# A change to a kernel

A Trainium2 kernel in raw Bass. Each change is traced through the code before it is run; then its result is given, and at the end why.

## The inputs

The reference program's inputs, by name, type and shape:

~~~text
x: float32 [1, 2048, 256]
ctx_1024: float32 [1, 1601, 256]
_lenS2: int32 [1]
L0_xattn_ln_g: float32 [256]
L0_xattn_ln_b: float32 [256]
L0_xattn_Wq: float32 [256, 1024]
L0_xattn_bq: float32 [1024]
L0_xattn_Wk: float32 [256, 1024]
L0_xattn_bk: float32 [1024]
L0_xattn_Wv: float32 [256, 1024]
L0_xattn_bv: float32 [1024]
L0_xattn_Wo: float32 [1024, 256]
L0_xattn_bo: float32 [256]
L0_ffn_gate_w: float32 [8, 256]
L0_ffn_w1: float32 [8, 512, 256]
L0_ffn_w2: float32 [8, 256, 512]
L0_ffn_w3: float32 [8, 512, 256]
~~~

## The kernel

This version passes the check below. Parts that the changes do not touch are left out, as marked.

~~~python
from contextlib import ExitStack
import concourse.bass as bass
from concourse import mybir
P = 128
F32 = mybir.dt.float32
BF16 = mybir.dt.bfloat16
I32 = mybir.dt.int32
U32 = mybir.dt.uint32
ALU = mybir.AluOpType
ACT = mybir.ActivationFunctionType
AX_X = mybir.AxisListType.X
S, D, H, HD = 2048, 256, 16, 64
L = 1601
E, FF = 8, 512
EPS = 1e-5
DT = D // P
KT = -(-L // P)
LP = KT * P
ST = S // P
PAIRS = H // 2
QC = 512
CH = S // QC
QT = QC // P
VW = 2 * HD + 1
BLOCKS = 2 * CH
LAG = 2
PRING = 4
QK_UNITS = 8
FT = FF // P
WC = 2 * DT * FF + FT * D
# ... lines 31 to 38 stand in the diff
        self.gsize = [2] * (kt // 2) + [1] * (kt % 2)
        self.groups = len(self.gsize)
# ... lines 41 to 62 left out
    def parts_of(self, s):
        i, m = divmod(s, self.groups)
        ahead, at = (2, m - self.groups + 2) if m >= self.groups - 2 else (1, m + 2)
# ... lines 66 to 80 left out
    def unit_block(self, u):
        kind, c = divmod(u, 4)
        n = (QC, self.kc)[kind]
        return kind, slice(c * n, (c + 1) * n), n
def for_key_count(engine, length, program):
    count = engine.value_load(length)
    def choose(plans):
        if len(plans) == 1:
            program(Plan(plans[0]))
            return
        with engine.If(count <= plans[0] * P):
            program(Plan(plans[0]))
        with engine.Else():
            choose(plans[1:])
    choose(KEY_TILES)
def need(eng, sem, index, per, count, least=0):
    if isinstance(index, int):
        if per * index + count > 0:
            eng.wait_ge(sem, per * index + count)
    else:
        assert per * least + count > 0
        eng.wait_ge(sem, index * per + count)
def hi_half(ap):
# ... lines 104 to 110 stand in the diff
        def maker(stack):
            def sb(name, shape, dt=F32):
                return stack.enter_context(nc.sbuf_tensor(name, shape, dt))
            def pb(name, shape, dt=F32):
                return stack.enter_context(nc.psum_tensor(name, shape, dt))
            return sb, pb
        sb, _ = maker(whole)
        cst = sb("cst", [P, 2 * P + KT + E + E * E + ST + MT])
        zeroed = sem("slots_zeroed")
        zeros = sb("zeros", [P, RW])
        ident_b = sb("ident_b", [P, P], BF16)
# ... lines 122 to 126 left out
        rank8 = cst[:, P + KT:P + KT + 8]
        with ExitStack() as upto_attend:
            sb, _ = maker(upto_attend)
            XH = sb("XH", [P, DT, S], BF16)
            XL = sb("XL", [P, DT, S], BF16)
            CHI = sb("CHI", [P, DT, LP], BF16)
            CLO = sb("CLO", [P, DT, LP], BF16)
# ... lines 134 to 146 left out
def prepare(nc, sem, maker, have):
    x, ctx_in, length, g, b = (have[k] for k in ("x", "ctx_in", "length", "g", "b"))
    rope, keypos, consts, cst = (have[k] for k in ("rope", "keypos", "consts", "cst"))
    zeros = have["zeros"]
# ... lines 151 to 154 left out
    XH, XL, CHI, CLO, ropeq, ropek, invalid, validc, ident_b, eps_col, ident = (have[k] for k in (
        "XH", "XL", "CHI", "CLO", "ropeq", "ropek", "invalid", "validc", "ident_b", "eps_col", "ident"))
    NT = KT + ST
    with ExitStack() as ctx:
        sb, pb = maker(ctx)
# ... lines 160 to 169 left out
        groups = [(r, t, min(t + GN, z)) for r, (a, z) in enumerate(rounds) for t in range(a, z, GN)]
# ... lines 171 to 210 left out
        with nc.Block() as block:
# ... lines 212 to 225 left out
            def _(act):
# ... lines 227 to 237 left out
                def scale(n):
                    hi, lo, d, t, k, at = turns[n]
# ... lines 240 to 243 left out
                def high(n):
                    hi, lo, d, t, k, at = turns[n]
# ... lines 246 to 374 left out
def attend(nc, sem, maker, have):
    XH, XL, CHI, CLO, ropeq, ropek, invalid, validc, ident_b = (have[k] for k in (
        "XH", "XL", "CHI", "CLO", "ropeq", "ropek", "invalid", "validc", "ident_b"))
# ... lines 378 to 382 left out
    x_slots, zeros, zeroed = (have[k] for k in ("x_slots", "zeros", "zeroed"))
    with ExitStack() as ctx:
        sb, pb = maker(ctx)
# ... lines 386 to 440 left out
        with nc.Block() as block:
# ... lines 442 to 640 left out
            def _(dve):
                def program(pl):
# ... lines 643 to 691 left out
                    def slot(p, s, last):
# ... lines 693 to 740 left out
            def _(pool):
                def program(pl):
# ... lines 743 to 745 left out
                    def sines(pair, u, least=0):
                        kind, cols, n = pl.unit_block(u)
# ... lines 748 to 750 left out
                    def sums(pair, u, least=0):
                        kind, cols, n = pl.unit_block(u)
# ... lines 753 to 756 left out
                    def qk_lo(pair, u, least=0):
                        kind, cols, n = pl.unit_block(u)
# ... lines 759 to 761 left out
                    def low(p, s):
                        g = pl.gsize[s % pl.groups]
                        need(pool, exp_done, p, BLOCKS * pl.kt, pl.tiles_of(s)[-1][0] + 1 + 2)
                        pool.tensor_tensor(prob_lo[:, s % PRING, 0:g, :], prob[:, s % PRING, 0:g, :],
                                           hi_half(prob[:, s % PRING, 0:g, :])[:, :, 1::2], ALU.subtract).then_inc(lo_pool, 1)
# ... lines 767 to 773 left out
                    def output(p, i):
                        need(pool, rden_made, p, BLOCKS, i + 1)
                        need(pool, o_stored[i % 2], p, 16 * BLOCKS // 2, 16 * (i // 2 + 1))
                        pool.tensor_tensor(o_out[:, i % 2, :, :], o_raw[:, i % 2, :, 0:HD], rden[:, i % 2, :].unsqueeze(2).to_broadcast([P, QT, HD]),
                                           ALU.mult).then_inc(o_made, 1)
                    def slot(p, s, last):
# ... lines 780 to 793 left out
                    pool.sem_inc(o_made, 2)
# ... lines 795 to 809 left out
            def _(sp):
                def program(pl):
                    def swap(pair, u, least=0):
                        kind, cols, n = pl.unit_block(u)
# ... lines 814 to 818 left out
                    def load_q(pair, a):
                        need(sp, qk_lo_made, pair, QK_UNITS, 4, 0 if isinstance(pair, int) else 1)
                        r = slice(a * HD, (a + 1) * HD)
# ... lines 822 to 824 left out
                    def load_k(pair, a):
                        need(sp, qk_lo_made, pair, QK_UNITS, 8, 0 if isinstance(pair, int) else 1)
                        n = pl.kt * P
                        r = slice(a * HD, (a + 1) * HD)
                        sp.dma_start(K1[a][0:HD, 0:n], next_hi[1][r, 0:n]).then_inc(k_loaded[a], 16)
                        sp.dma_start(K1[a][HD:P, 0:n], next_lo[1][r, 0:n]).then_inc(k_loaded[a], 16)
                        sp.dma_start(K2[a][0:HD, 0:n], next_hi[1][r, 0:n]).then_inc(k_loaded[a], 16)
# ... lines 832 to 841 stand in the diff
                        rows = o_dram[c * QC:(c + 1) * QC, :].rearrange("(t p) d -> p t d", p=P)
                        sp.dma_start(rows[:, :, bass.ds(p * P + a * HD, HD)], o_out[:, i % 2, :, :]).then_inc(o_stored[i % 2], 16)
                    def pair(p, last):
# ... lines 845 to 861 stand in the diff
                            load_q(p + 1, 1)
                            load_k(p + 1, 1)
                            load_v(p + 1, 1)
                    for i in range(2):
                        sp.sem_inc(o_stored[i], 16)
# ... lines 867 to 874 left out
                    for i in range(2):
                        sp.wait_ge(o_stored[i], 16 + 16 * PAIRS * BLOCKS // 2)
                for_key_count(sp, length, program)
def experts(nc, sem, maker, have):
    x, gate, w_exp, o_dram, out, wo_hi, wo_lo, bob = (have[k] for k in (
        "x", "gate", "w_exp", "o_dram", "out", "wo_hi", "wo_lo", "bob"))
    ident, ident_b, eps_col, rank8, cst, x_slots, zeroed = (have[k] for k in (
        "ident", "ident_b", "eps_col", "rank8", "cst", "x_slots", "zeroed"))
    with ExitStack() as both:
        sb, _ = maker(both)
        x1 = sb("x1", [P, ST, D])
        yrows = sb("yrows", [P, ST, RW])
# ... lines 887 to 900 stand in the diff
    J = H * HD // P
    with ExitStack() as ctx:
        sb, pb = maker(ctx)
# ... lines 904 to 916 left out
        wp = [pb(f"wp{i}", [P, 512]) for i in range(2)]
        yt = pb("yt", [P, 4, P])
        gp = pb("gp", [P, 512])
        o_loaded = [sem("o_loaded0"), sem("o_loaded1")]
        x_in_loaded = [sem(f"x_in_loaded{c}") for c in range(CH)]
# ... lines 922 to 924 left out
        wp_ready, x1_made, st_made, mv_made, sd_made, rs_made, nm_made = (sem(n) for n in (
            "wp_ready", "x1_made", "st_made", "mv_made", "sd_made", "rs_made", "nm_made"))
        yt_ready, yf_made, y_hi_made, y_lo_made, gp_ready, gp_read = (sem(n) for n in (
# ... lines 928 to 933 stand in the diff
        with nc.Block() as block:
            @block.sync
            def _(sp):
# ... lines 937 to 940 left out
                for c in range(CH):
                    sp.wait_ge(x1_made, QT * (c + 1))
                    sp.dma_start(out[0, c * QC:(c + 1) * QC, :].rearrange("(t p) d -> p t d", p=P),
                                 x1[:, c * QT:(c + 1) * QT, :]).then_inc(x1_stored, 16)
            @block.scalar
            def _(act):
                def load_x(c):
                    act.dma_start(x1[:, c * QT:(c + 1) * QT, :],
                                  x[0, c * QC:(c + 1) * QC, :].rearrange("(t p) d -> p t d", p=P)).then_inc(x_in_loaded[c], 16)
                load_x(0)
# ... lines 951 to 956 stand in the diff
                    t = step
# ... lines 958 to 962 left out
                    t = step - 2
# ... lines 964 to 966 left out
                    t = step - 4
                    if 0 <= t < ST:
# ... lines 969 to 972 left out
                        act.activation(yrows[:, t, 0:D].bitcast(BF16)[:, 0:D], normed[:, t % 2, :], ACT.Copy).then_inc(y_hi_made, 1)
                    n = step
                    if n < 2 * E:
                        act.wait_ge(we_loaded[n % WS], 16 * (n // WS + 1))
                        act.activation(half(we_hi, n), we32[:, n % WS, :], ACT.Copy).then_inc(we_hi_made, 1)
                        if n + 2 < 2 * E:
                            if n + 2 >= WS:
                                act.wait_ge(we_lo_made, n + 3 - WS)
# ... lines 981 to 988 stand in the diff
                        pool.wait_ge(we_hi_made, n + 1)
                        pool.tensor_tensor(half(we_lo, n), we32[:, n % WS, :], half(we_hi, n), ALU.subtract).then_inc(we_lo_made, 1)
                    t = step - 4
# ... lines 992 to 1001 stand in the diff
                        if t % QT == 0:
                            dve.wait_ge(x_in_loaded[t // QT], 16)
                        dve.tensor_tensor(x1[:, t, :], x1[:, t, :], bob[:], ALU.add).then_inc(bias_added, 1)
                        dve.wait_ge(bias_added, t + 1)
                        dve.wait_ge(wp_ready, t + 1)
                        dve.tensor_tensor(x1[:, t, :], wp[t % 2][:, 0:D], x1[:, t, :], ALU.add).then_inc(x1_made, 1)
                        dve.wait_ge(x1_made, t + 1)
                        dve.bn_stats(stats[:, t % 2, :], x1[:, t, :]).then_inc(st_made, 1)
                        dve.wait_ge(st_made, t + 1)
                        dve.bn_aggr(mv[:, t % 2, :], stats[:, t % 2, :]).then_inc(mv_made, 1)
                    t = step
                    if t < ST:
                        dve.wait_ge(oh_made, t + 1)
                        dve.tensor_tensor(OL[:, t % 2, :, :], ot[t % 2][:].rearrange("p b k c -> p (b k) c"), OH[:, t % 2, :, :],
                                          ALU.subtract).then_inc(ol_made, 1)
                    t = step - 3
                    if 0 <= t < ST:
                        dve.wait_ge(sd_made, t + 1)
                        dve.reciprocal(rstd[:, t % 2:t % 2 + 1], std[:, t % 2:t % 2 + 1]).then_inc(rs_made, 1)
                        dve.wait_ge(rs_made, t + 1)
                        if t >= 2:
                            dve.wait_ge(yt_ready, t - 1)
# ... lines 1024 to 1035 stand in the diff
                        pe.wait_ge(o_loaded[t % 2], 16 * (t // 2 + 1))
# ... lines 1037 to 1041 left out
                    t = step - 1
                    if 0 <= t < ST:
                        pe.wait_ge(ol_made, t + 1)
                        if t >= 2:
                            pe.wait_ge(x1_made, t - 1)
                        steps = [(z, w, j) for j in range(J) for z, w in ((OH, wo_hi), (OH, wo_lo), (OL, wo_hi))]
# ... lines 1048 to 1053 stand in the diff
                        if t >= 1:
# ... lines 1055 to 1058 left out
                    t = step - 5
                    if 0 <= t < ST:
                        pe.wait_ge(yf_made, t + 1)
                        if t == 0:
# ... lines 1063 to 1105 stand in the diff
        hid = sb("hid", [P, 2, FF])
        hid_lo = sb("hid_lo", [P, 2, FF], BF16)
        hT = sb("hT", [P, 2, 2, FT, P], BF16)
        y_out = sb("y_out", [P, TURN, D])
        p1 = pb("p1", [P, FF])
        p3 = pb("p3", [P, FF])
# ... lines 1112 to 1121 stand in the diff
        xt_ready, xt_made = sem("xt_ready"), sem("xt_made")
# ... lines 1123 to 1127 left out
        ht_hi_made, ht_lo_made = sem("ht_hi_made"), sem("ht_lo_made")
# ... lines 1129 to 1135 stand in the diff
        with nc.Block() as block:
            @block.sync
            def _(sp):
                def load(i, q=0):
                    if not isinstance(q, int) or i >= TURN:
                        need(sp, xt_ready, q, TURN, i - TURN + 1)
# ... lines 1142 to 1152 stand in the diff
                    load(i)
                body(turn, sp)
            @block.scalar
            def _(act):
# ... lines 1157 to 1160 left out
                def results(i, q=0):
# ... lines 1162 to 1166 left out
                    act.activation(y_out[:, i % TURN, :], py[i % 2][:, 0:D], ACT.Identity,
                                   scale=x_in[:, i % TURN, D + 1:D + 2]).then_inc(y_made, 1)
                def turn(q, tiles_, last):
                    for j in tiles_:
                        silu(j, q)
# ... lines 1172 to 1179 stand in the diff
            @block.gpsimd
            def _(pool):
                def store(i):
                    pool.wait_ge(x_tile[i % TURN], 16 * (i // TURN + 1))
                    pool.wait_ge(y_made, i + 1 + 2)
                    if i >= 1:
                        pool.wait_ge(y_stored[(i - 1) % TURN], 16 * ((i - 1) // TURN + 1))
# ... lines 1187 to 1275 stand in the diff
                def hidden(i, q=0):
                    need(dve, silu_made, q, TURN, i + 1)
                    need(dve, up3_ready, q, TURN, i + 1)
                    dve.tensor_tensor(hid[:, i % 2, :], act_s[:, i % 2, :], p3[:], ALU.mult).then_inc(hid_made, 1)
                def low(i, q=0):
                    need(dve, hid_made, q, TURN, i + 1 + 1)
                    dve.tensor_tensor(hid_lo[:, i % 2, :], hid[:, i % 2, :], hi_half(hid[:, i % 2, :])[:, 1::2],
                                      ALU.subtract).then_inc(hid_lo_made, 1)
# ... lines 1284 to 1287 left out
                def turn(q, tiles_, last):
                    for j in tiles_:
                        turn_low(j - 1, q)
                        hidden(j, q)
                        if not last or j + 1 < tiles_.stop:
                            turn_x(j + 1, q)
# ... lines 1294 to 1305 stand in the diff
                low(0)
                body(turn, dve)
                turn_low(MT - 1)
            @block.tensor
            def _(pe):
                def turn_x(i, q=0):
                    need(pe, x_tile[i % TURN], q, 16, 16 * (i // TURN + 1))
                    need(pe, xt_made, q, TURN, i)
                    for h in range(2):
                        for d in range(DT):
                            ins = pe.transpose(pxt[:, h, d, :], x_in[:, i % TURN, :].bitcast(BF16)[:, (h * DT + d) * P:(h * DT + d + 1) * P], ident_b[:])
                    ins.then_inc(xt_ready, 1)
                def up(expert, which, i, q=0):
# ... lines 1319 to 1324 left out
                    for n, (h, w, d) in enumerate(steps):
                        at = which * W3 + d * FF
# ... lines 1327 to 1339 left out
                def down(expert, i, q=0):
# ... lines 1341 to 1343 left out
                    for f in range(FT):
                        for n, (h, w) in enumerate(((0, we_hi), (0, we_lo), (1, we_hi))):
                            at = W2 + f * D
# ... lines 1347 to 1350 left out
                def turn(q, tiles_, last):
                    def owner_of(j):
                        return pe.value_load(owner[0:1, bass.ds(q * TURN + j, 1)], min_val=0, max_val=E - 1)
                    before, mine = owner_of(0), owner_of(1)
                    for j in tiles_:
                        up(mine, 0, j, q)
                        turn_hidden(j - 1, q)
                        up(mine, 1, j, q)
                        if not last or j + 1 < tiles_.stop:
                            turn_x(j + 1, q)
                        down(before, j - 1, q)
# ... lines 1362 to 1375 stand in the diff
                up(first, 0, 0)
# ... lines 1377 to 1379 left out
                turn_hidden(MT - 1)
                down(pe.value_load(owner[0:1, MT - 1:MT], min_val=0, max_val=E - 1), MT - 1)
# ... lines 1382 to 1424 left out
~~~

## The check

Each version is built for the chip and then run in the instruction-level simulator with its race detector on. The run must end, and the outputs must be finite and agree with the reference within bounds. A version can fail by a data race, a semaphore race, a deadlock, NaN or inf, wrong values, a read of memory that it has not written, or a refusal by the build. The simulator fills memory that was never written with NaN and refuses most reads of bytes that still belong to an earlier tile.

## Change 1, to the kernel above

~~~diff
--- before.py
+++ after.py
@@ -31,8 +31,9 @@
 MT = (2 * S + E * (P - 1)) // P
 KEY_TILES = (10, 11, 12, 13)
 RW = D + 2
-CLEAR_ROWS = -(-MT // (PAIRS - 1)) * P
-CLEAR_STEP = (MT * P - CLEAR_ROWS) // (PAIRS - 2)
+SLOT_ROWS = E * S + P
+CLEARS = SLOT_ROWS // P
+PAIR_CLEARS = -(-CLEARS // (PAIRS - 1))
 class Plan:
     def __init__(self, kt):
         self.kt = kt
@@ -104,7 +105,7 @@
     return ap.bitcast(BF16)
 def build(nc, x, ctx_in, length, g, b, w_pairs, b_pairs, bv_cols, wo, bo, gate, w_exp, rope, keypos, consts, out):
     o_dram = nc.dram_tensor("attention_out", [S, H * HD], F32, kind="Internal").ap()
-    x_slots = nc.dram_tensor("expert_inputs", [MT * P, RW], F32, kind="Internal").ap()
+    x_slots = nc.dram_tensor("expert_inputs", [SLOT_ROWS, RW], F32, kind="Internal").ap()
     with ExitStack() as whole:
         def sem(name):
             return whole.enter_context(nc.semaphore(name))
@@ -832,10 +833,10 @@
                     def load_v(pair, a):
                         need(sp, v_lo_made, pair, pl.v_units, pl.v_units, 0 if isinstance(pair, int) else 1)
                         sp.dma_start(VV[a][:, 0:pl.kt, :], next_v[:, a, 0:pl.kt, :]).then_inc(v_loaded[a], 16)
-                    def clear(p):
-                        some = bass.ds(p * CLEAR_STEP, CLEAR_ROWS)
-                        sp.dma_start(x_slots[some, :].rearrange("(t p) c -> p t c", p=P),
-                                     zeros[:].unsqueeze(1).to_broadcast([P, CLEAR_ROWS // P, RW])).then_inc(zeroed, 16)
+                    def clear(p, k):
+                        n = p * PAIR_CLEARS + k
+                        if k < PAIR_CLEARS and n < CLEARS:
+                            sp.dma_start(x_slots[n * P:(n + 1) * P, :], zeros[:]).then_inc(zeroed, 16)
                     def store(p, i):
                         a, c = set_of(i)
                         need(sp, o_made, p, BLOCKS, i + 1 + 2)
@@ -845,17 +846,19 @@
                         for s in range(LAG, BLOCKS * pl.groups + LAG):
                             if s % pl.groups == 1 and s > pl.groups:
                                 store(p, s // pl.groups - 1)
-                            if not last and s == pl.groups - 1:
-                                clear(p)
                             if last:
                                 continue
                             for u in range(QK_UNITS):
                                 if s == pl.hook_slot(u):
                                     swap(p + 1, u, 1)
+                                    clear(p, 2 * u)
+                                    clear(p, 2 * u + 1)
                             if s == pl.hook_slot(6) + 1:
                                 load_q(p + 1, 0)
                             if s == pl.hook_slot(9) + 1:
                                 load_k(p + 1, 0)
+                                for k in range(2 * QK_UNITS, PAIR_CLEARS):
+                                    clear(p, k)
                             if s == pl.hook_slot(12) + 1:
                                 load_v(p + 1, 0)
                         if not last:
@@ -887,14 +890,56 @@
         we_hi = sb("we_hi", [P, E, WC], BF16)
         we_lo = sb("we_lo", [P, E, WC], BF16)
         logits = sb("logits", [P, ST, E])
+        g8 = [sb(f"g8_{i}", [P, QT, E]) for i in range(3)]
+        pick = [sb(f"pick{i}", [P, QT, E]) for i in range(2)]
+        top = sb("top", [P, 4, QT])
+        ew = sb("ew", [P, 4, QT])
+        chosen = sb("chosen", [P, ST, E], BF16)
+        before_b = sb("before_b", [P, P], BF16)
+        ones_b = sb("ones_b", [P, P], BF16)
+        region = sb("region", [P, E])
+        count = sb("count", [P, E])
+        filled = sb("filled", [P, E, ST])
+        tiles = sb("tiles", [P, 4, E])
+        tri = sb("tri", [P, E, E])
+        slot_of = sb("slot_of", [P, QT, E])
+        slot_f = sb("slot_f", [P, 4, QT])
+        slot = sb("slot", [P, 2, ST], U32)
+        first_low = sb("first_low", [P, 2, QT])
+        ew_part = sb("ew_part", [P, 4, QT])
+        high_weight = sb("high_weight", [P, ST])
+        ended = sb("ended", [1, MT, E])
+        skipped = sb("skipped", [1, MT, E - 1])
+        owner_f = sb("owner_f", [1, 2, MT])
+        owner = sb("owner", [1, MT], I32)
+        scatter_f = sb("scatter_f", [1, 2, MT])
+        scatters = sb("scatters", [1, MT], I32)
+        row_f = sb("row_f", [1, 3, MT])
+        tile_row = sb("tile_row", [1, MT], I32)
         x1_stored = sem("x1_stored")
+        high_weighted, high_weights_set = sem("high_weighted"), sem("high_weights_set")
+        scattered_low, scattered_high = sem("scattered_low"), sem("scattered_high")
+        owner_made = sem("owner_made")
         project_out(nc, sem, maker, locals())
         mixture(nc, sem, maker, locals())
 def project_out(nc, sem, maker, have):
     x, gate, o_dram, ident, eps_col, x1, yrows, logits, cst, out, x1_stored = (have[k] for k in (
         "x", "gate", "o_dram", "ident", "eps_col", "x1", "yrows", "logits", "cst", "out", "x1_stored"))
-    at = 2 * P + KT + E + E * E
-    first_row, partition = cst[:, at:at + ST], cst[:, P:P + 1]
+    rank8, x_slots, zeroed = (have[k] for k in ("rank8", "x_slots", "zeroed"))
+    g8, pick, top, ew, chosen, before_b, ones_b, region, count, filled, tiles, tri = (have[k] for k in (
+        "g8", "pick", "top", "ew", "chosen", "before_b", "ones_b", "region", "count", "filled", "tiles", "tri"))
+    slot_of, slot_f, slot, first_low, ew_part, high_weight, ended, skipped, owner_f, owner = (have[k] for k in (
+        "slot_of", "slot_f", "slot", "first_low", "ew_part", "high_weight", "ended", "skipped", "owner_f", "owner"))
+    scatter_f, scatters, row_f, tile_row = (have[k] for k in ("scatter_f", "scatters", "row_f", "tile_row"))
+    high_weighted, high_weights_set, scattered_low, scattered_high, owner_made = (have[k] for k in (
+        "high_weighted", "high_weights_set", "scattered_low", "scattered_high", "owner_made"))
+    at = P + KT + E
+    rows_before = cst[:, at:at + P]
+    experts_before = cst[:, at + P:at + P + E * E]
+    multiples = cst[:, at + P + E * E:at + P + E * E + ST]
+    tile_numbers = cst[:, at + P + E * E + ST:at + P + E * E + ST + MT]
+    first_row, partition = multiples, cst[:, P:P + 1]
+    row_weights = yrows[:, :, D + 1]
     w_exp, we_hi, we_lo = (have[k] for k in ("w_exp", "we_hi", "we_lo"))
     HALF = WC // 2
     wo_hi, wo_lo, bob = (have[k] for k in ("wo_hi", "wo_lo", "bob"))
@@ -928,6 +973,12 @@
             "yt_ready", "yf_made", "y_hi_made", "y_lo_made", "gp_ready", "gp_read"))
         we_loaded = [sem(f"we_loaded{i}") for i in range(WS)]
         we_hi_made, we_lo_made = sem("we_hi_made"), sem("we_lo_made")
+        routed, picked, exp_made, chosen_made, pc_ready, pc_read, counted, slots_made, low_weighted = (sem(n) for n in (
+            "routed", "picked", "exp_made", "chosen_made", "pc_ready", "pc_read", "counted", "slots_made", "low_weighted"))
+        pc = gp[:, E:E + ST * E]
+        counts = gp[:, E + ST * E:2 * E + ST * E]
+        def batch(c):
+            return slice(c * QT, (c + 1) * QT)
         def half(w, n):
             return w[:, n // 2, (n % 2) * HALF:(n % 2 + 1) * HALF]
         STEPS = ST + 5
@@ -951,6 +1002,9 @@
                 act.dma_start(gate_sb[:], gate).then_inc(gate_loaded, 16)
                 def load_half(n):
                     act.dma_start(we32[:, n % WS, :], w_exp[n // 2, :, (n % 2) * HALF:(n % 2 + 1) * HALF]).then_inc(we_loaded[n % WS], 16)
+                def exponential(c):
+                    act.wait_ge(routed, c + 1)
+                    act.activation(ew[:, 0, :], top[:, 2, :], ACT.Exp).then_inc(exp_made, 1)
                 load_half(0)
                 load_half(1)
                 for step in range(STEPS):
@@ -981,8 +1035,28 @@
                             load_half(n + 2)
                     if step % QT == 0 and step // QT + 1 < CH:
                         load_x(step // QT + 1)
+                    if step >= 2 * QT + 1 and (step - 1) % QT == 0:
+                        exponential((step - 1) // QT - 2)
+                exponential(CH - 1)
             @block.gpsimd
             def _(pool):
+                def scatter_low(c):
+                    if c == 0:
+                        pool.wait_ge(zeroed, 16 * CLEARS)
+                    pool.wait_ge(slots_made, c + 1)
+                    pool.wait_ge(low_weighted, c + 1)
+                    pool.wait_ge(y_lo_made, QT * (c + 1))
+                    for t in range(c * QT, (c + 1) * QT):
+                        pool.indirect_dma_start(x_slots, bass.IndirectOffsetOnAxis(slot[:, 0, t:t + 1], 0),
+                                                yrows[:, t, :], None).then_inc(scattered_low, 16)
+                def scatter_high(c):
+                    pool.wait_ge(scattered_low, 16 * QT * (c + 1))
+                    pool.wait_ge(high_weighted, c + 1)
+                    pool.tensor_copy(row_weights[:, batch(c)], high_weight[:, batch(c)]).then_inc(high_weights_set, 1)
+                    pool.wait_ge(high_weights_set, c + 1)
+                    for t in range(c * QT, (c + 1) * QT):
+                        pool.indirect_dma_start(x_slots, bass.IndirectOffsetOnAxis(slot[:, 1, t:t + 1], 0),
+                                                yrows[:, t, :], None).then_inc(scattered_high, 16)
                 for step in range(STEPS):
                     n = step
                     if n < 2 * E:
@@ -992,10 +1066,90 @@
                     if 0 <= t < ST:
                         pool.wait_ge(y_hi_made, t + 1)
                         pool.tensor_tensor(yrows[:, t, 0:D].bitcast(BF16)[:, D:2 * D], normed[:, t % 2, :], yrows[:, t, 0:D].bitcast(BF16)[:, 0:D], ALU.subtract).then_inc(y_lo_made, 1)
+                    if step >= 2 * QT + 2 and step % QT == 2:
+                        scatter_low(step // QT - 2)
+                    if step >= 3 * QT and step % QT == 0:
+                        scatter_high(step // QT - 3)
+                scatter_low(CH - 1)
             @block.vector
             def _(dve):
+                chain = [0]
+                def then(ins):
+                    chain[0] += 1
+                    ins.then_inc(picked, 1)
+                    dve.wait_ge(picked, chain[0])
+                def choose(c):
+                    ranks = rank8.unsqueeze(1).to_broadcast([P, QT, E])
+                    left = logits[:, batch(c), :]
+                    dve.wait_ge(gp_read, QT * (c + 1))
+                    for k in range(2):
+                        def wide(row):
+                            return top[:, row, :].unsqueeze(2).to_broadcast([P, QT, E])
+                        then(dve.tensor_reduce(top[:, k, :], left, AX_X, ALU.max))
+                        then(dve.tensor_tensor(g8[0][:], left, wide(k), ALU.is_ge))
+                        then(dve.tensor_tensor(g8[1][:], g8[0][:], ranks, ALU.mult))
+                        then(dve.tensor_reduce(top[:, 3, :], g8[1][:], AX_X, ALU.max))
+                        then(dve.tensor_tensor(pick[k][:], g8[1][:], wide(3), ALU.is_equal))
+                        if k == 0:
+                            then(dve.scalar_tensor_tensor(out=g8[2][:], in0=pick[0][:], scalar=-3e38, in1=left,
+                                                          op0=ALU.mult, op1=ALU.add))
+                            left = g8[2][:]
+                    dve.tensor_tensor(chosen[:, batch(c), :], pick[0][:], pick[1][:], ALU.add).then_inc(chosen_made, 1)
+                    dve.tensor_tensor(top[:, 2, :], top[:, 1, :], top[:, 0, :], ALU.subtract).then_inc(routed, 1)
+                def place(c):
+                    dve.wait_ge(pc_ready, c + 1)
+                    dve.tensor_tensor(slot_of[:], pc[:, c * QT * E:(c + 1) * QT * E].rearrange("p (t e) -> p t e", e=E),
+                                      region[:].unsqueeze(1).to_broadcast([P, QT, E]), ALU.add).then_inc(pc_read, 1)
+                    dve.wait_ge(pc_read, c + 1)
+                    for k in range(2):
+                        then(dve.tensor_tensor(g8[k][:], slot_of[:], pick[k][:], ALU.mult))
+                        then(dve.tensor_reduce(slot_f[:, k, :], g8[k][:], AX_X, ALU.add))
+                    then(dve.tensor_tensor(slot_f[:, 2, :], slot_f[:, 0, :], slot_f[:, 1, :], ALU.min))
+                    then(dve.tensor_tensor(slot_f[:, 3, :], slot_f[:, 0, :], slot_f[:, 1, :], ALU.max))
+                    dve.tensor_copy(slot[:, :, batch(c)], slot_f[:, 2:4, :]).then_inc(slots_made, 1)
+                def weights(c):
+                    dve.wait_ge(exp_made, c + 1)
+                    then(dve.tensor_scalar(ew[:, 1, :], ew[:, 0, :], 1.0, None, ALU.add))
+                    then(dve.reciprocal(ew[:, 2, :], ew[:, 1, :]))
+                    then(dve.tensor_tensor(ew[:, 3, :], ew[:, 0, :], ew[:, 2, :], ALU.mult))
+                    then(dve.tensor_tensor(first_low[:, 0, :], slot_f[:, 0, :], slot_f[:, 1, :], ALU.is_lt))
+                    then(dve.tensor_tensor(first_low[:, 1, :], slot_f[:, 0, :], slot_f[:, 1, :], ALU.is_gt))
+                    for k, (into, done) in enumerate(((row_weights[:, batch(c)], low_weighted), (high_weight[:, batch(c)], high_weighted))):
+                        for m in range(2):
+                            then(dve.tensor_tensor(ew_part[:, 2 * k + m, :], ew[:, 2 + m, :], first_low[:, (k + m) % 2, :], ALU.mult))
+                        dve.tensor_tensor(into, ew_part[:, 2 * k, :], ew_part[:, 2 * k + 1, :], ALU.add).then_inc(done, 1)
+                    dve.wait_ge(high_weighted, c + 1)
+                def owners():
+                    dve.wait_ge(counted, 1)
+                    then(dve.tensor_copy(count[:], counts))
+                    then(dve.tensor_tensor(filled[:], count[:].unsqueeze(2).to_broadcast([P, E, ST]),
+                                           multiples.unsqueeze(1).to_broadcast([P, E, ST]), ALU.is_gt))
+                    then(dve.tensor_reduce(tiles[:, 0, :], filled[:], AX_X, ALU.add))
+                    then(dve.tensor_tensor(tri[:], tiles[:, 0, :].unsqueeze(1).to_broadcast([P, E, E]),
+                                           experts_before.rearrange("p (a b) -> p a b", b=E), ALU.mult))
+                    then(dve.tensor_reduce(tiles[:, 1, :], tri[:], AX_X, ALU.add))
+                    then(dve.tensor_tensor(tiles[:, 2, :], tiles[:, 1, :], tiles[:, 0, :], ALU.add))
+                    then(dve.tensor_scalar(tiles[:, 3, :], tiles[:, 0, :], -float(P), float(S), ALU.mult, ALU.add))
+                    then(dve.tensor_tensor(ended[:], tile_numbers[0:1, :].unsqueeze(2).to_broadcast([1, MT, E]),
+                                           tiles[0:1, 2, :].unsqueeze(1).to_broadcast([1, MT, E]), ALU.is_ge))
+                    then(dve.tensor_reduce(owner_f[:, 0, :], ended[:], AX_X, ALU.add))
+                    then(dve.tensor_scalar(owner_f[:, 1, :], owner_f[:, 0, :], float(E - 1), None, ALU.min))
+                    then(dve.tensor_copy(owner[:], owner_f[:, 1, :]))
+                    then(dve.tensor_tensor(skipped[:], ended[:, :, 0:E - 1],
+                                           tiles[0:1, 3, 0:E - 1].unsqueeze(1).to_broadcast([1, MT, E - 1]), ALU.mult))
+                    then(dve.tensor_reduce(row_f[:, 0, :], skipped[:], AX_X, ALU.add))
+                    then(dve.scalar_tensor_tensor(out=row_f[:, 1, :], in0=tile_numbers[0:1, :], scalar=float(P), in1=row_f[:, 0, :],
+                                                  op0=ALU.mult, op1=ALU.add))
+                    then(dve.tensor_scalar(row_f[:, 2, :], row_f[:, 1, :], float(E * S), None, ALU.min))
+                    then(dve.tensor_copy(tile_row[:], row_f[:, 2, :]))
+                    then(dve.tensor_scalar(scatter_f[:, 0, :], tile_numbers[0:1, :], tiles[0:1, 2, 0:1], None, ALU.is_ge))
+                    then(dve.tensor_scalar(scatter_f[:, 1, :], scatter_f[:, 0, :], 1.0, None, ALU.add))
+                    dve.tensor_copy(scatters[:], scatter_f[:, 1, :]).then_inc(owner_made, 1)
                 ids = yrows[:].bitcast(I32)
                 dve.tensor_scalar(ids[:, :, D], first_row, partition, None, ALU.add)
+                dve.tensor_copy(before_b[:], rows_before)
+                dve.memset(ones_b[:], 1.0)
+                dve.tensor_scalar(region[:], rank8, -float(S), float(E * S), ALU.mult, ALU.add)
                 for step in range(STEPS):
                     t = step - 2
                     if 0 <= t < ST:
@@ -1024,12 +1178,32 @@
                             dve.wait_ge(y_lo_made, t - 1)
                         dve.tensor_scalar(normed[:, t % 2, :], x1[:, t, :], mv[:, t % 2, 0:1], rstd[:, t % 2:t % 2 + 1],
                                           ALU.subtract, ALU.mult).then_inc(nm_made, 1)
+                    if step >= 2 * QT + 1 and (step - 1) % QT == 0:
+                        place((step - 1) // QT - 2)
+                    if step >= 2 * QT + 2 and (step - 2) % QT == 0:
+                        weights((step - 2) // QT - 2)
                     t = step - 5
                     if 0 <= t < ST:
                         dve.wait_ge(gp_ready, t + 1)
                         dve.tensor_copy(logits[:, t, :], gp[:, 0:E]).then_inc(gp_read, 1)
+                    if step >= 2 * QT and step % QT == 0:
+                        choose(step // QT - 2)
+                place(CH - 1)
+                weights(CH - 1)
+                owners()
             @block.tensor
             def _(pe):
+                def places(c):
+                    pe.wait_ge(chosen_made, c + 1)
+                    mine = pc[:, c * QT * E:(c + 1) * QT * E]
+                    pe.matmul(mine, before_b[:], chosen[:, batch(c), :].rearrange("p t e -> p (t e)"), start=True, stop=False)
+                    for t in range(c * QT):
+                        pe.matmul(mine, ones_b[:], chosen[:, t:t + 1, :].to_broadcast([P, QT, E]), start=False, stop=False)
+                    for t in range(c * QT, (c + 1) * QT - 1):
+                        ins = pe.matmul(mine[:, (t + 1 - c * QT) * E:QT * E], ones_b[:],
+                                        chosen[:, t:t + 1, :].to_broadcast([P, (c + 1) * QT - 1 - t, E]),
+                                        start=False, stop=t == (c + 1) * QT - 2)
+                    ins.then_inc(pc_ready, 1)
                 for step in range(STEPS):
                     t = step
                     if t < ST:
@@ -1048,6 +1222,8 @@
                         for n, (z, w, j) in enumerate(steps):
                             ins = pe.matmul(wp[t % 2][:, 0:D], z[:, t % 2, j, :], w[:, j, :], start=n == 0, stop=n == len(steps) - 1)
                         ins.then_inc(wp_ready, 1)
+                    if step >= 2 * QT + 1 and (step - 1) % QT == 0:
+                        places((step - 1) // QT - 2)
                     t = step - 4
                     if 0 <= t < ST:
                         pe.wait_ge(nm_made, t + 1)
@@ -1063,43 +1239,25 @@
                             pe.wait_ge(gate_loaded, 16)
                         else:
                             pe.wait_ge(gp_read, t)
+                        if t >= QT and t % QT == 0:
+                            pe.wait_ge(pc_read, t // QT)
                         for d in range(DT):
                             ins = pe.matmul(gp[:, 0:E], YF[:, t % 2, d, :], gate_sb[:, d, :], start=d == 0, stop=d == DT - 1)
                         ins.then_inc(gp_ready, 1)
+                places(CH - 1)
+                for t in range(ST):
+                    ins = pe.matmul(counts, ones_b[:], chosen[:, t, :], start=t == 0, stop=t == ST - 1)
+                ins.then_inc(counted, 1)
 def mixture(nc, sem, maker, have):
-    out, x1, yrows, we_hi, we_lo, logits = (have[k] for k in ("out", "x1", "yrows", "we_hi", "we_lo", "logits"))
-    cst, rank8, ident_b, x_slots, zeroed, x1_stored = (have[k] for k in ("cst", "rank8", "ident_b", "x_slots", "zeroed", "x1_stored"))
-    at = P + KT + E
-    rows_before = cst[:, at:at + P]
-    experts_before = cst[:, at + P:at + P + E * E]
-    multiples = cst[:, at + P + E * E:at + P + E * E + ST]
-    tile_numbers = cst[:, at + P + E * E + ST:at + P + E * E + ST + MT]
+    out, yrows, we_hi, we_lo = (have[k] for k in ("out", "yrows", "we_hi", "we_lo"))
+    ident_b, x_slots, x1_stored = (have[k] for k in ("ident_b", "x_slots", "x1_stored"))
+    slot, high_weight, owner, scatters, tile_row = (have[k] for k in ("slot", "high_weight", "owner", "scatters", "tile_row"))
+    high_weighted, high_weights_set, scattered_low, scattered_high, owner_made = (have[k] for k in (
+        "high_weighted", "high_weights_set", "scattered_low", "scattered_high", "owner_made"))
     W3, W2 = DT * FF, 2 * DT * FF
     TURN = 6
     with ExitStack() as ctx:
         sb, pb = maker(ctx)
-        g8 = [sb(f"g8_{i}", [P, ST, E]) for i in range(3)]
-        pick = [sb(f"pick{i}", [P, ST, E]) for i in range(2)]
-        top = sb("top", [P, 4, ST])
-        ew = sb("ew", [P, 4, ST])
-        chosen = sb("chosen", [P, ST, E], BF16)
-        before_b = sb("before_b", [P, P], BF16)
-        ones_b = sb("ones_b", [P, P], BF16)
-        count = sb("count", [P, E])
-        filled = sb("filled", [P, E, ST])
-        tiles = sb("tiles", [P, 4, E])
-        tri = sb("tri", [P, E, E])
-        slot_of = sb("slot_of", [P, ST, E])
-        slot_f = sb("slot_f", [P, 4, ST])
-        slot = sb("slot", [P, 2, ST], U32)
-        first_low = sb("first_low", [P, 2, ST])
-        ew_part = sb("ew_part", [P, 4, ST])
-        high_weight = sb("high_weight", [P, ST])
-        ended = sb("ended", [1, MT, E])
-        owner_f = sb("owner_f", [1, 2, MT])
-        owner = sb("owner", [1, MT], I32)
-        scatter_f = sb("scatter_f", [1, 2, MT])
-        scatters = sb("scatters", [1, MT], I32)
         x_in = sb("x_in", [P, TURN, RW])
         xT = sb("xT", [P, 2, 2, DT, P], BF16)
         act_s = sb("act_s", [P, 2, FF])
@@ -1112,10 +1270,6 @@
         pxt = pb("pxt", [P, 2, DT, P], BF16)
         pht = [pb(f"pht{i}", [P, 2, FT, P], BF16) for i in range(2)]
         py = [pb(f"py{i}", [P, 512]) for i in range(2)]
-        pc = pb("pc", [P, 512])
-        routed, picked, exp_made, chosen_made, counted, slots_made, low_weighted, high_weighted, owner_made = (sem(n) for n in (
-            "routed", "picked", "exp_made", "chosen_made", "counted", "slots_made", "low_weighted", "high_weighted", "owner_made"))
-        scattered_low, scattered_high = sem("scattered_low"), sem("scattered_high")
         rows_placed = sem("rows_placed")
         load_turn = sem("load_turn")
         x_tile = [sem(f"x_tile{i}") for i in range(TURN)]
@@ -1129,7 +1283,6 @@
         down_ready = sem("down_ready")
         y_made = sem("y_made")
         y_stored = [sem(f"y_stored{i}") for i in range(TURN)]
-        high_weights_set = sem("high_weights_set")
         row_weights = yrows[:, :, D + 1]
         def body(program, engine):
             program(0, range(1, MT), True)
@@ -1142,11 +1295,13 @@
                         sp.wait_ge(y_stored[i % TURN], 16 * (i // TURN))
                     sp.sem_inc(load_turn, 1)
                     sp.wait_ge(rows_placed, sp.value_load(scatters[0:1, bass.ds(q * TURN + i, 1)], min_val=1, max_val=2))
-                    sp.dma_start(x_in[:, i % TURN, :], x_slots[bass.ds((q * TURN + i) * P, P), :]).then_inc(x_tile[i % TURN], 16)
+                    row = sp.value_load(tile_row[0:1, bass.ds(q * TURN + i, 1)], min_val=0, max_val=E * S)
+                    sp.dma_start(x_in[:, i % TURN, :], x_slots[bass.ds(row, P), :]).then_inc(x_tile[i % TURN], 16)
                 def turn(q, tiles_, last):
                     for j in tiles_:
                         if not last or j + TURN < tiles_.stop:
                             load(j + TURN, q)
+                sp.sem_inc(rows_placed, 1)
                 sp.wait_ge(owner_made, 1)
                 sp.wait_ge(scattered_low, 16 * ST)
                 for i in range(TURN + 1):
@@ -1172,8 +1327,6 @@
                         results(j - 1, q)
                 act.sem_inc(y_made, 2)
                 act.sem_inc(ht_hi_made, 1)
-                act.wait_ge(routed, 1)
-                act.activation(ew[:, 0, :], top[:, 2, :], ACT.Exp).then_inc(exp_made, 1)
                 silu(0)
                 body(turn, act)
                 results(MT - 1)
@@ -1187,89 +1340,22 @@
                     ids = x_in[:, i % TURN, :].bitcast(I32)[:, D:D + 1]
                     pool.indirect_dma_start(out[0], bass.IndirectOffsetOnAxis(ids, 0), y_out[:, i % TURN, :], None,
                                             bounds_check=S - 1, oob_is_err=False, compute_op=ALU.add).then_inc(y_stored[i % TURN], 16)
-                pool.sem_inc(rows_placed, 1)
-                pool.wait_ge(zeroed, 16 * (PAIRS - 1))
-                pool.wait_ge(slots_made, 1)
-                pool.wait_ge(low_weighted, 1)
-                for k in range(2):
-                    if k == 1:
-                        pool.wait_ge(scattered_low, 16 * ST)
-                        pool.wait_ge(high_weighted, 1)
-                        pool.tensor_copy(row_weights, high_weight[:]).then_inc(high_weights_set, 1)
-                        pool.wait_ge(high_weights_set, 1)
-                    for t in range(ST):
-                        pool.indirect_dma_start(x_slots, bass.IndirectOffsetOnAxis(slot[:, k, t:t + 1], 0),
-                                                yrows[:, t, :], None).then_inc((scattered_low, scattered_high)[k], 16)
+                last = slice((CH - 1) * QT, ST)
+                pool.wait_ge(scattered_low, 16 * ST)
+                pool.wait_ge(high_weighted, CH)
+                pool.tensor_copy(row_weights[:, last], high_weight[:, last]).then_inc(high_weights_set, 1)
+                pool.wait_ge(high_weights_set, CH)
+                for t in range((CH - 1) * QT, ST):
+                    pool.indirect_dma_start(x_slots, bass.IndirectOffsetOnAxis(slot[:, 1, t:t + 1], 0),
+                                            yrows[:, t, :], None).then_inc(scattered_high, 16)
                 pool.wait_ge(scattered_high, 16 * ST)
                 pool.sem_inc(rows_placed, 1)
-                pool.wait_ge(scattered_low, 16 * ST)
                 pool.wait_ge(x1_stored, 16 * CH)
                 for i in range(MT):
                     store(i)
                 pool.wait_ge(y_stored[(MT - 1) % TURN], 16 * ((MT - 1) // TURN + 1))
             @block.vector
             def _(dve):
-                chain = [0]
-                def then(ins):
-                    chain[0] += 1
-                    ins.then_inc(picked, 1)
-                    dve.wait_ge(picked, chain[0])
-                def choose():
-                    ranks = rank8.unsqueeze(1).to_broadcast([P, ST, E])
-                    left = logits
-                    for k in range(2):
-                        def wide(row):
-                            return top[:, row, :].unsqueeze(2).to_broadcast([P, ST, E])
-                        then(dve.tensor_reduce(top[:, k, :], left[:], AX_X, ALU.max))
-                        then(dve.tensor_tensor(g8[0][:], left[:], wide(k), ALU.is_ge))
-                        then(dve.tensor_tensor(g8[1][:], g8[0][:], ranks, ALU.mult))
-                        then(dve.tensor_reduce(top[:, 3, :], g8[1][:], AX_X, ALU.max))
-                        then(dve.tensor_tensor(pick[k][:], g8[1][:], wide(3), ALU.is_equal))
-                        if k == 0:
-                            then(dve.scalar_tensor_tensor(out=g8[2][:], in0=pick[0][:], scalar=-3e38, in1=logits[:],
-                                                          op0=ALU.mult, op1=ALU.add))
-                            left = g8[2]
-                    dve.tensor_tensor(chosen[:], pick[0][:], pick[1][:], ALU.add).then_inc(chosen_made, 1)
-                    dve.tensor_tensor(top[:, 2, :], top[:, 1, :], top[:, 0, :], ALU.subtract).then_inc(routed, 1)
-                def place():
-                    dve.wait_ge(counted, 1)
-                    then(dve.tensor_copy(count[:], py[0][:, 0:E]))
-                    then(dve.tensor_tensor(filled[:], count[:].unsqueeze(2).to_broadcast([P, E, ST]),
-                                           multiples.unsqueeze(1).to_broadcast([P, E, ST]), ALU.is_gt))
-                    then(dve.tensor_reduce(tiles[:, 0, :], filled[:], AX_X, ALU.add))
-                    then(dve.tensor_tensor(tri[:], tiles[:, 0, :].unsqueeze(1).to_broadcast([P, E, E]),
-                                           experts_before.rearrange("p (a b) -> p a b", b=E), ALU.mult))
-                    then(dve.tensor_reduce(tiles[:, 1, :], tri[:], AX_X, ALU.add))
-                    then(dve.tensor_scalar(tiles[:, 3, :], tiles[:, 1, :], float(P), None, ALU.mult))
-                    then(dve.tensor_tensor(slot_of[:], pc[:, 0:ST * E].rearrange("p (t e) -> p t e", e=E),
-                                           tiles[:, 3, :].unsqueeze(1).to_broadcast([P, ST, E]), ALU.add))
-                    for k in range(2):
-                        then(dve.tensor_tensor(g8[k][:], slot_of[:], pick[k][:], ALU.mult))
-                        then(dve.tensor_reduce(slot_f[:, k, :], g8[k][:], AX_X, ALU.add))
-                    then(dve.tensor_tensor(slot_f[:, 2, :], slot_f[:, 0, :], slot_f[:, 1, :], ALU.min))
-                    then(dve.tensor_tensor(slot_f[:, 3, :], slot_f[:, 0, :], slot_f[:, 1, :], ALU.max))
-                    dve.tensor_copy(slot[:], slot_f[:, 2:4, :]).then_inc(slots_made, 1)
-                def owners():
-                    then(dve.tensor_tensor(tiles[:, 2, :], tiles[:, 1, :], tiles[:, 0, :], ALU.add))
-                    then(dve.tensor_tensor(ended[:], tile_numbers[0:1, :].unsqueeze(2).to_broadcast([1, MT, E]),
-                                           tiles[0:1, 2, :].unsqueeze(1).to_broadcast([1, MT, E]), ALU.is_ge))
-                    then(dve.tensor_reduce(owner_f[:, 0, :], ended[:], AX_X, ALU.add))
-                    then(dve.tensor_scalar(owner_f[:, 1, :], owner_f[:, 0, :], float(E - 1), None, ALU.min))
-                    then(dve.tensor_copy(owner[:], owner_f[:, 1, :]))
-                    then(dve.tensor_scalar(scatter_f[:, 0, :], tile_numbers[0:1, :], tiles[0:1, 2, 0:1], None, ALU.is_ge))
-                    then(dve.tensor_scalar(scatter_f[:, 1, :], scatter_f[:, 0, :], 1.0, None, ALU.add))
-                    dve.tensor_copy(scatters[:], scatter_f[:, 1, :]).then_inc(owner_made, 1)
-                def weights():
-                    dve.wait_ge(exp_made, 1)
-                    then(dve.tensor_scalar(ew[:, 1, :], ew[:, 0, :], 1.0, None, ALU.add))
-                    then(dve.reciprocal(ew[:, 2, :], ew[:, 1, :]))
-                    then(dve.tensor_tensor(ew[:, 3, :], ew[:, 0, :], ew[:, 2, :], ALU.mult))
-                    then(dve.tensor_tensor(first_low[:, 0, :], slot_f[:, 0, :], slot_f[:, 1, :], ALU.is_lt))
-                    then(dve.tensor_tensor(first_low[:, 1, :], slot_f[:, 0, :], slot_f[:, 1, :], ALU.is_gt))
-                    for k, (into, done) in enumerate(((row_weights, low_weighted), (high_weight[:], high_weighted))):
-                        for m in range(2):
-                            then(dve.tensor_tensor(ew_part[:, 2 * k + m, :], ew[:, 2 + m, :], first_low[:, (k + m) % 2, :], ALU.mult))
-                        dve.tensor_tensor(into, ew_part[:, 2 * k, :], ew_part[:, 2 * k + 1, :], ALU.add).then_inc(done, 1)
                 def turn_x(i, q=0):
                     need(dve, xt_ready, q, TURN, i + 1)
                     dve.tensor_copy(xT[:, i % 2, :, :, :], pxt[:]).then_inc(xt_made, 1)
@@ -1294,12 +1380,6 @@
                         low(j, q)
                 dve.sem_inc(hid_made, 1)
                 dve.sem_inc(ht_lo_made, 1)
-                dve.tensor_copy(before_b[:], rows_before)
-                dve.memset(ones_b[:], 1.0)
-                choose()
-                place()
-                weights()
-                owners()
                 turn_x(0)
                 hidden(0)
                 turn_x(1)
@@ -1362,14 +1442,6 @@
                         if j + 1 < tiles_.stop:
                             before, mine = mine, owner_of(j + 1)
                 pe.sem_inc(down_ready, 2)
-                pe.wait_ge(chosen_made, 1)
-                pe.matmul(pc[:, 0:ST * E], before_b[:], chosen[:].rearrange("p t e -> p (t e)"), start=True, stop=False)
-                for t in range(ST - 1):
-                    pe.matmul(pc[:, (t + 1) * E:ST * E], ones_b[:], chosen[:, t:t + 1, :].to_broadcast([P, ST - 1 - t, E]),
-                              start=False, stop=t == ST - 2)
-                for t in range(ST):
-                    ins = pe.matmul(py[0][:, 0:E], ones_b[:], chosen[:, t, :], start=t == 0, stop=t == ST - 1)
-                ins.then_inc(counted, 1)
                 pe.wait_ge(owner_made, 1)
                 first = pe.value_load(owner[0:1, 0:1], min_val=0, max_val=E - 1)
                 turn_x(0)
~~~

### Trace

1. The hunks, in order.
   - Constants: `SLOT_ROWS`, `CLEARS` and `PAIR_CLEARS` replace the clear rows and step.
   - `build`: `x_slots` grows to `SLOT_ROWS` rows.
   - attend/sync: `clear(p, k)` writes one 128-row piece, called at the hooks, on `zeroed`.
   - `experts`: routing tiles and five semaphores move to the outer scope, and `region`, `skipped`, `row_f` and `tile_row` are new.
   - `project_out`: names, `pc` and `counts` as columns of `gp`, and `pc_ready`/`pc_read`.
   - Scalar: `exponential(c)`. Pool: `scatter_low(c)`, `scatter_high(c)`. Vector: `choose`, `place` and `weights` per batch, then `owners`. Tensor: `places(c)`, a wait before gates, and the count matmuls.
   - `mixture`: routing removed, loads by `tile_row`, `rows_placed` raised by sync and pool, and pool keeps the last high scatter.

2. Clears. SLOT_ROWS = 8*2048+128 = 16512, CLEARS = 129, PAIR_CLEARS = ceil(129/7) = 19. For p = 0, k runs over 0..15 at the eight hooks and 16..18 beside `load_k`. For p = 6, n = 114..132 and `n < CLEARS` keeps 114..128. In total 129 DMAs add 16 each, which meets `pool.wait_ge(zeroed, 16 * CLEARS)`. Row 16511 is covered.

3. Is `p` a Python int? `if k < PAIR_CLEARS and n < CLEARS` and `x_slots[n * P:(n + 1) * P, :]` need one. The loop that calls `pair` is left out. `need` accepts both kinds, and so does `isinstance(pair, int)`. The old `bass.ds(p * CLEAR_STEP, CLEAR_ROWS)` fits a run-time p, yet `mixture` shows the same style with `program(0, range(1, MT), True)`, where q is the int 0. This stays open as a build risk.

4. Slots. `region = rank8 * -2048 + 16384`; with ranks 8-e (the constants are not printed) this gives e*2048, and `place` adds the earlier count. `tile_row` = 128*j plus, for each ended expert among the first seven, 2048-128*tiles. A tile j of expert e therefore lands at e*2048+128*(j-before). `ALU.min` with 16384 caps spare tiles at the last zero piece, and 16384+128 = 16512 is in bounds. Spare tiles below the cap lie past expert 7's tiles and hold copies of `zeros`. The float values are exact.

5. Constant columns. The old `first_row` began at 2P+KT+E+E*E. The new `multiples` begins at (P+KT+E)+P+E*E, the same column.

6. Batch schedule. ST = 16, QT = 4, STEPS = 21. Vector runs `choose` at steps 8, 12, 16, 20 (c = 0..3), `place` at 9, 13, 17 and after the loop, and `weights` at 10, 14, 18 and after. Tensor runs `places` at 9, 13, 17 and after. Scalar runs `exponential` at the end of 9, 13, 17 and after. At step 9 tensor waits `chosen_made >= 1`, raised by vector at step 8 after `gp_read` 4, which needs tensor's gate t=3 of step 8. Vector's step-9 `place(0)` waits `pc_ready` 1, and tensor needs only `ol_made` 9 and earlier work for it. Vector's step 10 waits `exp_made` 1 from scalar's step 9. No cycle appears.

7. Reuse of batch tiles. `choose(1)` overwrites `top` and `pick` at step 12. Scalar's read of `top[:, 2, :]` for c=0 ended before `weights(0)` passed `exp_made >= 1`, and `place(0)` is earlier on vector with waits between. `exponential(1)` overwrites `ew[:, 0, :]` only after `routed` 2, later than `weights(0)`.

8. Scatters. Pool: `scatter_low` at 10, 14, 18 and after the loop; `scatter_high` at 12, 16, 20. The latter waits `scattered_low` 64, 128, 192, at which points exactly 4, 8, 12 low scatters have been issued, so each wait needs every one complete. `row_weights` of the batch changes only then. Low(1) can be in flight with high(0), but their slots differ by construction. `mixture` finishes batch 3 with `scattered_low` 256 and `high_weights_set` 4.

9. `rows_placed`. Sync adds 1 in its own program order before any wait on it; pool adds 1 after `scattered_high` 256. A wait for 2 needs both, and a wait for 1 is preceded by sync's own increment, so neither wait is released early. The two increments come from different engines, which leaves a small risk, not a fault.

10. Bits in the `gp` bank. Gate, `pc` and `counts` share one bank: columns 0..7, 8..135, 136..143. The Trainium skill (PSUM — Partial Sum Buffer) says a group's first matmul clears the written bits of the whole bank in the quadrants touched. Each group here is issued without interruption, so no open group loses its bits. Data of `pc` stays.

11. Engines in the `gp` bank. The same skill page says tensor writes and vector reads in one bank and quadrant collide even at disjoint columns. During the loop: before gate t=4 at step 9 tensor waits `pe.wait_ge(pc_read, t // QT)` = 1, so `place(0)` has read. t=8 waits 2, t=12 waits 3. `places(c)` starts after `chosen_made >= c+1`, and `choose(c)` waits `gp_read >= 4(c+1)`, so the logit reads are finished.

12. The last trip. After the loop tensor runs `places(CH - 1)`, whose last matmul raises `pc_ready` to 4. The next lines are `for t in range(ST): ins = pe.matmul(counts, ones_b[:], chosen[:, t, :], ...)`. Does anything hold these 16 writes until vector has read `pc`? Vector runs `place(3)`: `dve.wait_ge(pc_ready, c + 1)`, then a `tensor_tensor` reading `pc[:, 96:128]`, that is `gp` columns 104..135 on all 128 partitions, raising `pc_read` to 4. Tensor's only waits on `pc_read` are at t = 4, 8, 12 (values 1, 2, 3). No tensor line waits for 4, and the count matmuls carry no wait.

13. Could another line order them? `owners` waits `counted`, which orders the count writes before the copy of `counts`, not against the read in `place(3)`. The removed code wrote counts to `py[0]`, `pc` was its own tensor, and `place` waited `counted` after both groups. That separation and that wait are both gone. So vector's read and 16 writes on all four quadrants of one bank start from the same increment and overlap.

14. Other placements. The `yrows` id column is written at the start of vector's program, long before scatters. `before_b`, `ones_b` precede `chosen_made` on vector. SBUF totals cannot be formed from the printed lines.

15. Weighing. The unordered pair is tensor's `counts` writes against vector's `pc` read in `place(3)`, in bank `gp`, on every run. A refusal over the type of `p` would come earlier but rests on unseen lines. The `rows_placed` increments are weaker. The forecast is a data race in the form of a PSUM bank conflict at the end of `project_out`; a pass is possible if only overlapping bytes are compared.

Verdict before the run: it fails with a data race (chance of passing: 36 in 100).

### Result

The version failed with a data race.

~~~text
PsumBankConflict: PSUM bank conflict (core 0): DVE READ(gp) and the earlier PE WRITE(gp) both use PSUM bank 7, partitions 0-31, and nothing orders them: the earlier instruction is PE instruction #11546 and engine DVE is only synchronized with PE instructions through #11530.
Prior Instruction I-89284 :  PE Matmult out=[dt.float32@gp_set+136:[[512, 128], [1, 8]]] in=[dt.bfloat16@chosen_set+120:[[128, 128], [1, 8]], dt.bfloat16@ones_b_set:[[128, 128], [1, 128]]] start_tensor_calc=False stop_tensor_calc=True tile_size=(128, 128) tile_position=(0, 0)  update:S[counted]++1
Current Instruction I-88446 : DVE TensorTensor wait:S[pc_ready]>=4 out=[dt.float32@slot_of_set:[[32, 128], [1, 32]]] in=[dt.float32@gp_set+104:[[512, 128], [1, 32]], dt.float32@region_set:[[8, 128], [0, 4], [1, 8]]] op=AluOpType.add  update:S[pc_read]++1
~~~

## Trying a fix

Steps 12 and 13 found this fault. PE instruction #11546 is the last count matmul, raising `counted`; the DVE read of `gp` from column 104 is `place(3)`, released by `pc_ready` 4, when DVE is synchronized only through #11530. PE needs a wait for `pc_read` 4 before the 16 count matmuls.

~~~diff
--- before.py
+++ after.py
@@ -1246,4 +1246,5 @@
                         ins.then_inc(gp_ready, 1)
                 places(CH - 1)
+                pe.wait_ge(pc_read, CH)
                 for t in range(ST):
                     ins = pe.matmul(counts, ones_b[:], chosen[:, t, :], start=t == 0, stop=t == ST - 1)
~~~

The read in `place(3)` raises `pc_read` to 4, so all 16 count writes follow it. That read needs only `pc_ready` 4, which comes before the new wait, and `owners` waits for `counted` later on vector, so no cycle arises. Counts and space stay as they were. What remains is a second fault hidden behind this one, in the scatters, the `rows_placed` increments or the loads by `tile_row` in `mixture`. A pass is more likely than not. Chance of passing: 66 in 100.

The patched version passed the check.

The pass confirms that `pe.wait_ge(pc_read, CH)` orders the read in `place(3)` before the 16 count writes, without a deadlock; the patched version was not run on a chip. This cures the fault. It gives up only the overlap of the count matmuls with that read, which the shared bank rules out anyway, and keeps the rest of the change. The printed lines show no second place to mend.

## Why change 1 failed

The rule is on the skill page "PSUM — Partial Sum Buffer": a TensorE write and a VectorE read of one bank and quadrant at the same time collide, even at disjoint columns. Before the change, separate PSUM tensors and the wait for `counted` ahead of both reads kept the two engines apart.

A chip is exposed too. Where the accesses coincide, the page gives status 1004 and mostly wrong data for the reader, here the values behind `slot_of`. Actual overlap on a chip was not run.

The trace in hindsight. The forecast was right. Step 12 decided it. Step 13 is false in "16 writes on all four quadrants of one bank start from the same increment": only the vector read waits for `pc_ready` 4; the writes wait for nothing and simply follow in tensor's stream.

Step 3's doubt about the type of `p` is settled, since the version built and ran to this point. Step 9's doubt about `rows_placed` is settled for the checker: the patched version keeps both increments and passes. Step 4 rested on unprinted constants for `rank8`; the pass supports it. The counts of steps 2 and 8, 129 clears and scatter waits of 64, 128 and 192, hold.

To carry over. When results that had their own PSUM tensors are packed into one bank, check the last trip too: after the final group, any further matmul into that bank must be ordered against the other engine's last read in the same quadrants, even at disjoint columns. A wait on that read is one way; holding the read until the matmuls have finished is another.
